# A change to a kernel

A Trainium2 kernel in raw Bass. Each change is traced through the code before it is run; then its result is given, and at the end why.

## The inputs

From the reference program:

~~~python
kernel_name = 'mk_gnn_preln_d1_gnn_r8_719f78'
~~~

The reference program's inputs, by name, type and shape:

~~~text
x: float32 [12500, 128]
src: int32 [212500]
dst: int32 [212500]
edge_attr_128: float32 [212500, 128]
edge_weight1: float32 [212500, 1]
L0_gnn_Wq: float32 [128, 128]
L0_gnn_bq: float32 [128]
L0_gnn_Wk: float32 [128, 128]
L0_gnn_bk: float32 [128]
L0_gnn_Wv: float32 [128, 128]
L0_gnn_bv: float32 [128]
L0_gnn_Wo: float32 [128, 128]
L0_gnn_bo: float32 [128]
L0_gnn_lam: float32 []
~~~

## The kernel

This version passes the check below. Parts that the changes do not touch are left out, as marked.

~~~python
# ... lines 1 to 3 stand in the diff
ALU = mybir.AluOpType
ACT = mybir.ActivationFunctionType
AX_X = mybir.AxisListType.X
F32 = mybir.dt.float32
I32 = mybir.dt.int32
BF16 = mybir.dt.bfloat16
P = 128
N, E, F = 12500, 212500, 128
H, D = 8, 16
# ... lines 13 to 19 left out
NCH = -(-E // (P * P))
T = NCH * P
EPAD = P * T
SUP = 16
NSUP = P // SUP
# ... lines 25 to 30 stand in the diff
W1 = P + 1
ROW = 3 * CH
BIG = 2.0 ** 100
NN = NT + 1
NCOL = NCH * NSUP
NQUAD = NCOL // QUAD
NGRP = NCOL * NG
# ... lines 38 to 40 left out
assert NCOL >= NN and NB * LB == NN and NB % 2 and NCOL % QUAD == 0 and SUP * H == P
def need(eng, sem, n):
    if not isinstance(n, int) or n > 0:
        eng.wait_ge(sem, n)
# ... lines 45 to 51 stand in the diff
    x_v = x.rearrange("(p t) f -> p (t f)", p=P)
    q_v = q_tab[0:NPAD, :].rearrange("(p t) f -> p (t f)", p=P)
    v_v = v_tab.rearrange("(p t) f -> p (t f)", p=P)
    out_v = out.rearrange("(p t) f -> p (t f)", p=P)
    state_u = state.rearrange("(u p r) k -> u p r k", p=P, r=SUP)
    with ExitStack() as ctx:
        def sb(name, shape, dt=F32):
            return ctx.enter_context(nc.sbuf_tensor(name, shape, dt))
        def sem(name):
            return ctx.enter_context(nc.semaphore(name))
        ident = sb("ident", [P, P])
# ... lines 63 to 69 stand in the diff
        bases = sb("bases", [1, T], I32)
        last_i = sb("last_i", [P, NT + 1], I32)
        has = sb("has", [P, NT])
        fix_i = sb("fix_i", [P, 1], I32)
# ... lines 74 to 78 left out
def node_pass(nc, env):
    ident, wk_sb, bk_col, heads, square_sb, first_f, nid, nidh = (env[k] for k in (
        "ident", "wk_sb", "bk_col", "heads", "square_sb", "first_f", "nid", "nidh"))
    bases, fix_i, whole_pen, cont_pen, pa_tab = (env[k] for k in (
        "bases", "fix_i", "whole_pen", "cont_pen", "pa_tab"))
    x_v, q_v, v_v, q_tab, dst_rows, dst_prev, dst_first, near_tab = (env[k] for k in (
        "x_v", "q_v", "v_v", "q_tab", "dst_rows", "dst_prev", "dst_first", "near_tab"))
    NLOAD = 11
    PARTS = (range(0, HALF // 2 + 1), range(HALF // 2 + 1, HALF))
    with ExitStack() as ctx:
        def sb(name, shape, dt=F32):
            return ctx.enter_context(nc.sbuf_tensor(name, shape, dt))
        def psum(name, shape):
            return ctx.enter_context(nc.psum_tensor(name, shape, F32))
        def sem(name):
            return ctx.enter_context(nc.semaphore(name))
        xs = sb("xs", [P, NT, F])
# ... lines 96 to 100 left out
        hb = sb("hb", [P, 2, HALF, F])
        hT = sb("hT", [P, 2, HALF, P])
        qs = sb("qs", [P, 2, HALF, F])
        vs = sb("vs", [P, 2, HALF, F])
        hT_ps = psum("hT_ps", [P, 2, 8, P])
        qv_ps = psum("qv_ps", [P, 8, 2 * F])
        dst_i = sb("dst_i", [P, 2, T], I32)
        dst_f = sb("dst_f", [P, T])
        prev_f = sb("prev_f", [P, T])
        same = sb("same", [P, T])
        first_i = sb("first_i", [P, T], I32)
        dist_sb = sb("dist_sb", [P, T])
        clipped = sb("clipped", [P, T])
        power = sb("power", [P, T])
# ... lines 115 to 118 left out
        wqv_sb = sb("wqv_sb", [P, 2 * F])
        bqv_sb = sb("bqv_sb", [P, 2 * F])
        zeros = sb("zeros", [P, F])
        rel = sb("rel", [P, T])
        rel2_i = sb("rel2_i", [P, T], I32)
        rel2 = power
        high_i, low_i = dst_i[:, 0, :], dst_i[:, 1, :]
        near = sb("near", [P, 5, T], BF16)
# ... lines 127 to 129 left out
        pa = sb("pa", [P, NCH, 2, W1])
        pen = pa[:, :, 0, 1:W1]
        att = pa[:, :, 1, 1:W1]
        def by_chunk(tile):
            return tile[:, :].rearrange("p (c i) -> p c i", i=P)
        consts = sem("consts")
# ... lines 136 to 162 left out
        near_out = sem("near_out")
# ... lines 164 to 166 left out
        def _(sp):
            def load(k, b):
                need(sp, stat_step, k - 1)
                sp.dma_start(xs[:, bass.ds(k * HALF, HALF), :].rearrange("p t f -> p (t f)"),
                             x_v[:, bass.ds(k * HALF * F, HALF * F)]).then_inc(x_in[b], 16)
            def store(k, b):
                sp.wait_ge(qv_copied, 2 * k + 2)
                sp.dma_start(q_v[:, bass.ds(k * HALF * F, HALF * F)], qs[:, b, :, :]).then_inc(q_out[b], 16)
                sp.dma_start(v_v[:, bass.ds(k * HALF * F, HALF * F)], vs[:, b, :, :]).then_inc(q_out[b], 16)
            load(0, 0)
            load(1, 1)
            sp.dma_start(ident[:, :], env["ident_in"]).then_inc(consts, 16)
            sp.dma_start(nid[:, :], env["iota_in"]).then_inc(consts, 16)
            sp.dma_start(wqv_sb[:, :], env["wqvT"]).then_inc(consts, 16)
            sp.dma_start(bqv_sb[:, :], env["bqv"].to_broadcast([P, 2 * F])).then_inc(consts, 16)
# ... lines 182 to 188 stand in the diff
            sp.dma_start(dst_i[:, 1, :], dst_prev).then_inc(dst_in, 16)
            sp.dma_start(first_i[:, :], dst_first[:, 0:T].to_broadcast([P, T])).then_inc(first_in, 16)
            load(2, 0)
            load(3, 1)
            sp.dma_start(bases[:, :], env["tile_first"]).then_inc(consts, 16)
# ... lines 194 to 199 left out
            for k in range(NSTEP - 6, NSTEP):
                store(k, k % 2)
            sp.wait_ge(zeros_ready, 1)
# ... lines 203 to 210 stand in the diff
            sp.dma_start(pa_tab[:, :, (A - 1) * W1:], pa[:, :, :, :].rearrange("p c k i -> p c (k i)")
                         ).then_inc(pa_out, 16)
            sp.wait_ge(near_out, 16 * 5)
            sp.wait_ge(pa_out, 16 * A)
# ... lines 215 to 217 left out
            sp.wait_ge(consts, 16 * NLOAD)
        @block.scalar
        def _(act):
            def spread(k, b):
                act.wait_ge(mv_ready, k + 1)
                nc.scalar.activation(sd[:, bass.ds(k * HALF, HALF)], mv[:, b, :, 1], ACT.Sqrt,
                                     bias=eps_sb[:, 0:1]).then_inc(sd_ready, 1)
            def norm_relu(k, b):
                act.wait_ge(nmr_ready, k + 1)
                for j in range(HALF):
                    n = bass.ds(k * HALF + j, 1)
# ... lines 229 to 231 left out
            def copy_turned(k, b):
                act.wait_ge(hT_ready, k + 1)
                need(act, qv_ready, 2 * k - 2)
                nc.scalar.copy(hT[:, b, :, :], hT_ps[:, b, 0:HALF, :]).then_inc(hT_copied, 1)
# ... lines 236 to 261 left out
        def _(pe):
            def turn(k, b):
                pe.wait_ge(h_ready, k + 1)
                need(pe, hT_copied, k - 1)
                for j in range(HALF):
                    t = nc.tensor.transpose(hT_ps[:, b, j, :], hb[:, b, j, :], ident[:, :])
                t.then_inc(hT_ready, 1)
            def project(k, b):
                pe.wait_ge(hT_copied, k + 1)
                for part, tiles in enumerate(PARTS):
                    need(pe, qv_copied, 2 * k - 1 + part)
# ... lines 273 to 275 left out
            pe.wait_ge(consts, 16 * NLOAD)
# ... lines 277 to 286 left out
        def _(pool):
            nc.gpsimd.memset(near[:, 3:5, :], 1.0).then_inc(near_ready, 1)
# ... lines 289 to 299 left out
            nc.gpsimd.tensor_copy(near[:, 2, :], rel[:, :]).then_inc(near_ready, 1)
            nc.gpsimd.tensor_tensor(rel2[:, :], rel[:, :], rel[:, :], ALU.mult).then_inc(pool_step, 1)
# ... lines 302 to 306 left out
            nc.gpsimd.tensor_copy(near[:, 0, :], high_i).then_inc(near_ready, 1)
            nc.gpsimd.tensor_copy(near[:, 1, :], low_i).then_inc(near_ready, 1)
        @block.vector
        def _(dve):
            nc.vector.memset(eps_sb[:, :], EPS).then_inc(made, 1)
            nc.vector.memset(zeros[:, :], 0.0).then_inc(zeros_ready, 1)
            def normalise(k, b):
# ... lines 314 to 317 left out
                nc.vector.scalar_tensor_tensor(out=nmr[:, n], in0=mv[:, b, :, 0], scalar=-1.0, in1=rstd[:, n],
                                               op0=ALU.mult, op1=ALU.mult).then_inc(nmr_ready, 1)
# ... lines 320 to 331 left out
            def take_qv(k, w, b):
                need(dve, q_out[b], 32 * w)
                for part, tiles in enumerate(PARTS):
                    dve.wait_ge(qv_ready, 2 * k + 1 + part)
                    j0, j1 = tiles[0], tiles[-1] + 1
                    for o, c0 in ((qs, 0), (vs, F)):
                        c = nc.vector.tensor_tensor(o[:, b, j0:j1, :], qv_ps[:, j0:j1, c0:c0 + F],
                                                    bqv_sb[:, None, c0:c0 + F].to_broadcast([P, j1 - j0, F]),
# ... lines 340 to 354 left out
            dve.wait_ge(consts, 16 * NLOAD)
            nc.vector.tensor_scalar(nidh[:, :], nid[:, 0:NCOL], 0.5, None, ALU.add)
# ... lines 357 to 362 left out
            nc.vector.tensor_scalar(pen, by_chunk(same), -1.0, BIG, ALU.add, ALU.mult).then_inc(step, 1)
            nc.vector.tensor_tensor(prev_f[:, :], dst_f[:, :], nfirst[:, 1:2].to_broadcast([P, T]), ALU.is_equal
# ... lines 365 to 369 left out
            nc.vector.tensor_scalar(nfirst[:, 2:3], nfirst[:, 0:1], float(T), -1.0, ALU.is_equal, ALU.add
# ... lines 371 to 373 left out
            nc.vector.scalar_tensor_tensor(out=whole_pen[:, :], in0=nfirst[:, 2:3], scalar=BIG, in1=cont_pen[:, :],
                                           op0=ALU.mult, op1=ALU.add).then_inc(step, 1)
# ... lines 376 to 382 left out
            nc.vector.scalar_tensor_tensor(out=at_f[:, 2:3], in0=at_f[:, 0:1], scalar=float(SUP),
                                           in1=nid[:, NCOL:NCOL + 1], op0=ALU.mult, op1=ALU.add).then_inc(step, 1)
            dve.wait_ge(step, 15)
            nc.vector.scalar_tensor_tensor(out=at_f[:, 0:1], in0=at_f[:, 1:2], scalar=float(P), in1=at_f[:, 2:3],
                                           op0=ALU.mult, op1=ALU.add).then_inc(step, 1)
# ... lines 388 to 401 left out
            nc.vector.tensor_tensor(att, by_chunk(power), by_chunk(keep), ALU.mult).then_inc(pa_ready, 1)
def edge_pass(nc, env):
    ident, wk_sb, bk_col, heads, square_sb, first_f, nid, nidh = (env[k] for k in (
        "ident", "wk_sb", "bk_col", "heads", "square_sb", "first_f", "nid", "nidh"))
    bases, last_i, has, fix_i, whole_pen, cont_pen = (env[k] for k in (
# ... lines 407 to 413 stand in the diff
        def psum(name, shape):
            return ctx.enter_context(nc.psum_tensor(name, shape, F32))
        def sem(name):
# ... lines 417 to 425 stand in the diff
        prod = sb("prod", [P, 2, A, GRP * P])
        terms = sb("terms", [P, 4, A, W1])
        sums = sb("sums", [P, 2, 3, A, W1])
        diffs = sb("diffs", [P, 2, A, P])
        shifted = sb("shifted", [P, A, P])
        held = sb("held", [P, NSUP, 3, A])
        rows = sb("rows", [P, 2, SUP, ROW])
        sign_out = sb("sign_out", [P, T], BF16)
        signs = sb("signs", [P, NCOL])
# ... lines 435 to 437 left out
        cnt = sb("cnt", [P, NN])
        last_f = sb("last_f", [P, NN])
        edge_i = sb("edge_i", [P, 4, NT], I32)
# ... lines 441 to 447 stand in the diff
        open_ = part_of(5 * P, 3, W1)
        diff, fac, scaled = (part_of(5 * P + 3 * W1 + 2 * P * k, 2, P) for k in range(3))
        carry_t = onehot[0:CH, 0, 0:3 * P].rearrange("p (k n) -> p k n", k=3)
        pens = sb("pens", [P, 2, CH])
        carry = sb("carry", [P, 3, CH])
        fix = sb("fix", [P, 3, CH])
        best = sb("best", [P, CH])
        cdiff = sb("cdiff", [P, 2, CH])
        cfac = sb("cfac", [P, 2, CH])
        part = sb("part", [P, 2, 2, CH])
# ... lines 458 to 467 stand in the diff
        pa_in = [sem(f"pa_in{q}") for q in range(QUAD)]
        q_in = [sem(f"q_in{r}") for r in range(RING)]
        window_in = [sem(f"window_in{r}") for r in range(RING)]
        squares_ready = sem("squares_ready")
# ... lines 472 to 474 left out
        qd_ready = sem("qd_ready")
        qd_copied = sem("qd_copied")
# ... lines 477 to 489 left out
        rows_ready = sem("rows_ready")
# ... lines 491 to 523 left out
        def exists(h, q, m):
            return not (isinstance(h, int) and not 0 <= NG * (QUAD * h + q) + m < NGRP)
        def slot(q, m):
            return (NG * q + m) % RING, (NG * q + m) // RING
        def scanned(h, q):
            return None if isinstance(h, int) and QUAD * h + q < 1 else QUAD * h + q - 1
        @block.sync
        def _(sp):
            def unit(h, q):
                u = QUAD * h + q
                need(sp, qs_turned, NG * (u - QUAD + 1))
# ... lines 535 to 543 stand in the diff
                for g in range(NG):
                    r, _ = slot(q, g)
                    _, base = nc.values_load_multi_w_load_instructions(
                        bases[0:1, bass.ds(u * SUP + g * GRP, GRP)], engines=(mybir.EngineType.SP,),
# ... lines 548 to 554 stand in the diff
                                 [SUP, H, (A + 1) * W1])).then_inc(pa_in[q], 16)
            over_units(sp, unit)
            for b in range(2):
                sp.wait_ge(rows_out[b], 16 * (NCOL // 2))
            sp.dma_start(ends_rows[:, :, :].rearrange("p k c -> p (k c)"), state_u[NCOL - NSUP:NCOL, P - 1, :, :]
# ... lines 560 to 562 left out
        def _(pool):
            def unit(h, q):
                u = QUAD * h + q
                pool.wait_ge(idx_in[q], 16 * (h + 1))
                for g in range(NG):
                    r, _ = slot(q, g)
                    need(pool, qs_turned, NG * u + g - RING + 1)
                    pool.sem_inc(pool_turns, 1)
                    for j in range(GRP):
                        pool.indirect_dma_start(
                            out=qsrc[:, r, j, :], out_offset=None, in_=q_tab,
                            in_offset=bass.IndirectOffsetOnAxis(
                                ap=idx_sb[:, q, g * GRP + j:g * GRP + j + 1], axis=0)
                        ).then_inc(q_in[r], 16)
            over_units(pool, unit)
            def batch(m, b):
                need(pool, rows_used, m - 1)
                nc.gpsimd.tensor_copy(tile_b[:, b, :], tile_i[:, bass.ds(m * LB, LB)]).then_inc(tiles_copied, 1)
                pool.wait_ge(tiles_copied, m + 1)
                pool.sem_inc(pool_turns, 1)
                for j in range(LB):
                    pool.indirect_dma_start(out=rows_i[:, b, j * P:(j + 1) * P], out_offset=None, in_=dst_rows,
                                            in_offset=bass.IndirectOffsetOnAxis(ap=tile_b[:, b, j:j + 1], axis=0)
                                            ).then_inc(rows_in[b], 16)
            pool.wait_ge(tiles_ready, 1)
            for b in range(2):
                pool.wait_ge(k_ready, NG * (NCOL - QUAD + 1 + b))
# ... lines 590 to 593 left out
            for b in range(2):
                pool.wait_ge(rows_out[b], 16 * (NCOL // 2))
            pool.indirect_dma_start(out=fix[:, :, :].rearrange("p k c -> p (k c)"), out_offset=None, in_=state,
                                    in_offset=bass.IndirectOffsetOnAxis(ap=fix_i[:, 0:1], axis=0)
# ... lines 598 to 600 left out
            pool.indirect_dma_start(out=state, out_offset=bass.IndirectOffsetOnAxis(ap=fix_i[:, 0:1], axis=0),
# ... lines 602 to 605 left out
        def _(pe):
            def sums_of_heads(h, q, m):
                n = NG * (QUAD * h + q) + m
                g = m % NG
                pe.wait_ge(prods_ready, n + 1)
                if g == 0:
                    need(pe, logits_copied, QUAD * h + q + m // NG)
                for j in range(GRP):
                    t = nc.tensor.matmul(lg_ps[2 * SUP * j:2 * SUP * (j + 1), 0:A * P], heads[:, g, :],
                                         prod[:, m % 2, :, j * P:(j + 1) * P], start=g == 0, stop=g == NG - 1)
                t.then_inc(heads_summed, 1)
            def squares(h, q, m):
                n = NG * (QUAD * h + q) + m
                p, g = (q + m // NG) % QUAD, m % NG
# ... lines 620 to 628 stand in the diff
                if g == 0:
                    pe.wait_ge(ea_in[p], 16 * (h + (q + m // NG) // QUAD + 1))
                need(pe, k_copied, n)
                nc.tensor.matmul(k_ps[:, :], wk_sb[:, :], ea_sb[:, p, g * GRP * P:(g + 1) * GRP * P],
                                 start=True, stop=True).then_inc(k_ready, 1)
            def pick(h, q, m):
                n = NG * (QUAD * h + q) + m
                r, w = slot(q, m)
# ... lines 637 to 645 stand in the diff
                r, w = slot(q, m)
                need(pe, prods_ready, n - 1)
                pe.wait_ge(q_in[r], 16 * GRP * (2 * h + w + 1))
                for j in range(GRP):
                    t = nc.tensor.transpose(qs_ps[:, m % 2, j * P:(j + 1) * P], qsrc[:, r, j, :], ident[:, :])
                t.then_inc(qs_turned, 1)
            def turn_sums(v, b, k):
                if k == 0:
# ... lines 654 to 662 stand in the diff
                v = scanned(h, q)
                for g in range(NG):
                    if exists(h, q, g - 1):
                        sums_of_heads(h, q, g - 1)
                    if exists(h, q, g + 2):
                        squares(h, q, g + 2)
                    if exists(h, q, g + 1):
# ... lines 670 to 678 stand in the diff
            squares(0, 0, 1)
            keys(0, 0, 0)
            pick(0, 0, 0)
# ... lines 682 to 684 left out
            turn_sums(NCOL - 2, 0, 1)
            turn_sums(NCOL - 2, 0, 2)
            for k in range(3):
                turn_sums(NCOL - 1, 1, k)
            pe.wait_ge(ends_in, 16)
            pe.wait_ge(pens_ready, 2)
# ... lines 691 to 697 stand in the diff
                t = nc.tensor.transpose(sq_ps[:, k * CH:(k + 1) * CH], carry_t[:, k, :], ident[0:CH, 0:CH])
            t.then_inc(carry_turned, 1)
        @block.scalar
        def _(act):
            def pick_mask(h, q, m):
                n = NG * (QUAD * h + q) + m
                act.wait_ge(squares_ready, n + 1)
                need(act, qd_ready, n - 1)
                nc.scalar.activation(onehot[:, m % 2, :], sq_ps[:, :], ACT.Relu, bias=1.0, scale=-1.0
                                     ).then_inc(onehot_ready, 1)
            def take_k(h, q, m):
                n = NG * (QUAD * h + q) + m
                act.wait_ge(k_ready, n + 1)
                need(act, prods_ready, n - 1)
                nc.scalar.activation(kq[:, m % 2, 0, :], k_ps[:, :], ACT.Identity, bias=bk_col[:, 0:1]
                                     ).then_inc(k_copied, 1)
# ... lines 714 to 720 stand in the diff
                                     scale=-1.0, accum_out=signs[:, bass.ds(u, 1)]).then_inc(signs_ready, 1)
            def take_logits(v):
                act.wait_ge(heads_summed, NG * (v + 1))
                need(act, sums_ready, v)
                nc.scalar.copy(terms[:, 1, :, 1:W1], lg_ps[:, 0:A * P].rearrange("p (a i) -> p a i", a=A)
                               ).then_inc(logits_copied, 1)
                need(act, held_ready, v - 1)
                nc.scalar.copy(terms[:, 1:4, :, 0], held[:, bass.ds(v % NSUP, 1), :, :].rearrange("p s k a -> p (s k) a")
                               ).then_inc(terms_ready, 1)
            def exps(v):
                act.wait_ge(diffs_ready, v + 1)
                nc.scalar.activation(terms[:, 0:3:2, :, 1:W1], diffs[:, :, :, :], ACT.Exp, scale=SCALE
                                     ).then_inc(exps_ready, 1)
            def take_rows(v, b, k):
                act.wait_ge(sums_turned, 3 * v + k + 1)
# ... lines 736 to 742 stand in the diff
                               sums[:, b, :, :, P]).then_inc(held_ready, 1)
            def store(v, b):
                act.wait_ge(rows_ready, 3 * (v + 1))
# ... lines 746 to 754 stand in the diff
                for g in range(NG):
                    if exists(h, q, g + 2):
                        pick_mask(h, q, g + 2)
# ... lines 758 to 771 stand in the diff
                        take_rows(v, 1 - q % 2, 0)
            act.wait_ge(ones_ready, 3)
            pick_mask(0, 0, 0)
            pick_mask(0, 0, 1)
            take_k(0, 0, 0)
# ... lines 777 to 785 stand in the diff
            act.wait_ge(cdiff_ready, 1)
            nc.scalar.activation(cfac[:, :, :], cdiff[:, :, :], ACT.Exp, scale=SCALE).then_inc(cfac_ready, 1)
            for b in range(2):
                act.wait_ge(rows_out[b], 16 * (NCOL // 2))
        @block.vector
        def _(dve):
# ... lines 792 to 794 left out
            def products(h, q, g):
                n = NG * (QUAD * h + q) + g
                dve.wait_ge(qs_turned, n + 1)
                dve.wait_ge(k_copied, n + 1)
                dve.wait_ge(qd_copied, n + 1)
                need(dve, heads_summed, n - 1)
                nc.vector.tensor_tensor(prod[:, g % 2, 0:2, :],
                                        qs_ps[:, g % 2, :].unsqueeze(1).to_broadcast([P, 2, GRP * P]),
                                        kq[:, g % 2, :, :], ALU.mult)
                nc.vector.tensor_tensor(prod[:, g % 2, 2, :], kq[:, g % 2, 0, :], kq[:, g % 2, 1, :], ALU.mult
                                        ).then_inc(prods_ready, 1)
            def running_max(v, p, n, b):
                dve.wait_ge(terms_ready, v + 1)
                dve.wait_ge(pa_in[p], 16 * n)
                need(dve, sums_turned, 3 * (v - 1))
                need(dve, held_ready, v - 1)
                pen = pa_sb[:, p, 0:A, :]
                nc.vector.tensor_tensor_scan(sums[:, b, 0, :, :].rearrange("p a i -> p (a i)"),
# ... lines 813 to 816 left out
                nc.vector.tensor_tensor(shifted[:, :, :], sums[:, b, 0, :, 0:P],
                                        pen[:, :, 1:W1], ALU.add).then_inc(shift_ready, 1)
                nc.vector.tensor_tensor(diffs[:, 1, :, :], terms[:, 1, :, 1:W1], sums[:, b, 0, :, 1:W1], ALU.subtract)
                dve.wait_ge(shift_ready, v + 1)
                nc.vector.tensor_tensor(diffs[:, 0, :, :], shifted[:, :, :], sums[:, b, 0, :, 1:W1], ALU.subtract
                                        ).then_inc(diffs_ready, 1)
            def running_sums(v, p, b):
                dve.wait_ge(exps_ready, v + 1)
                nc.vector.tensor_tensor(terms[:, 3, :, 1:W1], terms[:, 2, :, 1:W1],
                                        pa_sb[:, p, A, 1:W1].unsqueeze(1).to_broadcast([P, A, P]), ALU.mult
                                        ).then_inc(weighted_ready, 1)
                dve.wait_ge(weighted_ready, v + 1)
                for k in (1, 2):
                    s = nc.vector.tensor_tensor_scan(sums[:, b, k, :, :].rearrange("p a i -> p (a i)"),
                                                     terms[:, 0, :, :].rearrange("p a i -> p (a i)"),
                                                     terms[:, k + 1, :, :].rearrange("p a i -> p (a i)"), 0.0,
                                                     ALU.mult, ALU.add)
                s.then_inc(sums_ready, 1)
            def find_tiles():
                dve.wait_ge(signs_ready, NN)
                nc.vector.tensor_scalar(last_f[:, :], signs[:, 0:NN], 0.5, T // 2 - 1.0, ALU.mult, ALU.add
# ... lines 838 to 842 left out
            def unit(h, q):
                v = scanned(h, q)
                if isinstance(h, int) and QUAD * h + q == NCOL - 2:
                    find_tiles()
                p, n = (q - 1) % QUAD, h + (q + QUAD - 1) // QUAD
                for g in range(NG):
                    products(h, q, g)
                    if g == 1 and v is not None:
                        running_max(v, p, n, 1 - q % 2)
                    if g == 3 and v is not None:
                        running_sums(v, p, 1 - q % 2)
            over_units(dve, unit)
            running_max(NCOL - 1, QUAD - 1, NQUAD, 1)
            running_sums(NCOL - 1, QUAD - 1, 1)
            le = prod[:, 0, :, :].rearrange("p a n -> p (a n)")[:, 0:LB * P].rearrange("p (l i) -> p l i", i=P)
            def count(m):
                b = m % 2
                dve.wait_ge(rows_in[b], 16 * LB * (m // 2 + 1))
                need(dve, rows_used, m)
                nc.vector.tensor_tensor(le, rows_i[:, b, :].rearrange("p (l i) -> p l i", i=P),
                                        nid[:, m * LB:(m + 1) * LB].unsqueeze(2).to_broadcast([P, LB, P]), ALU.is_le
                                        ).then_inc(le_ready, 1)
                dve.wait_ge(le_ready, m + 1)
                nc.vector.tensor_reduce(cnt[:, m * LB:(m + 1) * LB], le, AX_X, ALU.add).then_inc(rows_used, 1)
# ... lines 867 to 873 stand in the diff
                                             ).then_inc(join_step, 1)
                dve.wait_ge(join_step, 2)
                nc.vector.tensor_tensor(diff[:, 0, :], open_[:, 0, 0:P], ends[:, 3, :], ALU.add
                                        ).then_inc(join_step, 1)
                nc.vector.tensor_tensor(diff[:, 1, :], ends[:, 0, :], open_[:, 0, 1:W1], ALU.subtract)
                dve.wait_ge(join_step, 3)
                nc.vector.tensor_tensor(diff[:, 0, :], diff[:, 0, :], open_[:, 0, 1:W1], ALU.subtract
                                        ).then_inc(diff_ready, 1)
                dve.wait_ge(fac_ready, 1)
                for k in range(2):
                    m = nc.vector.tensor_tensor(scaled[:, k, :], ends[:, 1 + k, :], fac[:, 1, :], ALU.mult)
                m.then_inc(join_step, 1)
                dve.wait_ge(join_step, 4)
                for k in range(2):
                    m = nc.vector.tensor_tensor_scan(open_[:, 1 + k, 1:W1], fac[:, 0, :], scaled[:, k, :], 0.0,
                                                     ALU.mult, ALU.add)
                m.then_inc(join_step, 1)
                dve.wait_ge(join_step, 5)
                nc.vector.tensor_tensor(carry_t[:, 0, :], open_[:, 0, 0:P], ends[:, 4, :], ALU.add
# ... lines 893 to 896 left out
                nc.vector.tensor_copy(carry[:, :, :], sq_ps[:, 0:ROW].rearrange("p (k c) -> p k c", k=3)
                                      ).then_inc(join_step, 1)
            def join_fix():
# ... lines 900 to 907 left out
                for k in range(2):
                    nc.vector.tensor_tensor(part[:, k, 0, :], carry[:, 1 + k, :], cfac[:, 0, :], ALU.mult)
                    m = nc.vector.tensor_tensor(part[:, k, 1, :], fix[:, 1 + k, :], cfac[:, 1, :], ALU.mult)
# ... lines 911 to 915 left out
            def place(m0, m1):
                n = [edge_f[:, k, m0:m1] for k in range(8)]
                e_i, low_i, row_i, four_i = (edge_i[:, k, m0:m1] for k in range(4))
                at, low, tile, row, over, four, left, sofar = n
                dve.wait_ge(step, 3)
                nc.vector.tensor_scalar(at, last_f[:, m0 + 1:m1 + 1], -1.0, 0.0, ALU.add, ALU.max
                                        ).then_inc(edge_step, 1)
                dve.wait_ge(edge_step, 1)
                nc.vector.tensor_copy(e_i, at).then_inc(edge_step, 1)
# ... lines 925 to 929 left out
                nc.vector.tensor_tensor(tile, at, low, ALU.subtract).then_inc(edge_step, 1)
                dve.wait_ge(edge_step, 5)
                nc.vector.tensor_scalar(row, tile, 1.0 / (P * NCH), 0.5 / NCH - 0.5, ALU.mult, ALU.add
# ... lines 933 to 938 left out
                nc.vector.scalar_tensor_tensor(out=left, in0=row, scalar=-float(T), in1=tile, op0=ALU.mult, op1=ALU.add
                                               ).then_inc(edge_step, 1)
                dve.wait_ge(edge_step, 9)
                nc.vector.tensor_scalar(over, left, float(T), None, ALU.is_ge).then_inc(edge_step, 1)
                dve.wait_ge(edge_step, 10)
                nc.vector.tensor_tensor(row, row, over, ALU.add).then_inc(edge_step, 1)
                nc.vector.scalar_tensor_tensor(out=left, in0=over, scalar=-float(T), in1=left, op0=ALU.mult,
# ... lines 946 to 949 left out
                nc.vector.tensor_scalar(four_i, row_i, SUP - 1, None, ALU.bitwise_and).then_inc(edge_step, 1)
# ... lines 951 to 963 left out
                nc.vector.tensor_copy(last_i[:, m0 + 1:m1 + 1], at).then_inc(edge_step, 1)
            nc.vector.tensor_copy(pens[:, 0, :], whole_pen[:, 0:1].to_broadcast([P, CH])).then_inc(pens_ready, 1)
            nc.vector.tensor_copy(pens[:, 1, :], cont_pen[:, 0:1].to_broadcast([P, CH])).then_inc(pens_ready, 1)
# ... lines 967 to 977 left out
            nc.vector.scalar_tensor_tensor(out=last_f[:, :], in0=tile_f[:, :], scalar=float(P), in1=cnt[:, :],
                                           op0=ALU.mult, op1=ALU.add).then_inc(step, 1)
# ... lines 980 to 982 left out
def out_pass(nc, env):
    ident, last_i, has, state, x_v, v_v, out_v = (env[k] for k in (
        "ident", "last_i", "has", "state", "x_v", "v_v", "out_v"))
    with ExitStack() as ctx:
        def sb(name, shape, dt=F32):
            return ctx.enter_context(nc.sbuf_tensor(name, shape, dt))
        def psum(name, shape):
            return ctx.enter_context(nc.psum_tensor(name, shape, F32))
# ... lines 991 to 1025 left out
        def _(sp):
            def load(w):
                for b in range(2):
                    k = 2 * w + b
                    need(sp, res_ready, k - 1)
                    sp.dma_start(xs[:, b, :, :], x_v[:, bass.ds(k * HALF * F, HALF * F)]).then_inc(in_sem[b], 16)
                    sp.dma_start(vs[:, b, :, :], v_v[:, bass.ds(k * HALF * F, HALF * F)]).then_inc(in_sem[b], 16)
            sp.dma_start(wo_sb[:, :], env["woT"]).then_inc(wo_in, 16)
            sp.dma_start(bo_sb[:, :], env["bo"].to_broadcast([P, F])).then_inc(wo_in, 16)
# ... lines 1035 to 1071 left out
        def _(act):
            def copy(k, b):
                act.wait_ge(hvT_ready, k + 1)
                nc.scalar.copy(hvT[:, b, :, :], hT_ps[:, b, 0:HALF, :]).then_inc(hvT_copied, 1)
            def store(k, b):
                act.wait_ge(res_ready, k + 1)
                act.dma_start(out_v[:, bass.ds(k * HALF * F, HALF * F)], res[:, b, :, :]).then_inc(res_out[b], 16)
# ... lines 1079 to 1081 left out
            with act.Fori(1, NSTEP // 2) as w:
                copy(2 * w, 0)
                store(2 * w - 1, 1)
                copy(2 * w + 1, 1)
# ... lines 1086 to 1090 left out
        def _(dve):
            def hand_over(k, b):
                nc.vector.tensor_copy(last_b[:, b, :], last_i[:, bass.ds(k * HALF + 1, HALF)]
                                      ).then_inc(batch_ready, 1)
            def scores(k, w, b):
# ... lines 1096 to 1098 left out
                nc.vector.tensor_tensor(ratio[:, :, :], st[:, b, :, 2, :], rden[:, :, :], ALU.mult
# ... lines 1100 to 1104 left out
                nc.vector.tensor_tensor(score_m[:, :, :], score[:, :, :],
                                        has[:, bass.ds(k * HALF, HALF)].unsqueeze(2).to_broadcast([P, HALF, H]),
                                        ALU.mult).then_inc(step[3], 1)
                dve.wait_ge(step[3], k + 1)
                dve.wait_ge(in_sem[b], 32 * (w + 1))
                nc.vector.tensor_tensor(hv[:, b, :, :].rearrange("p t (h d) -> p (t h) d", h=H),
                                        vs[:, b, :, :].rearrange("p t (h d) -> p (t h) d", h=H),
                                        score_m[:, :, :].rearrange("p t h -> p (t h)").unsqueeze(2).to_broadcast(
                                            [P, HALF * H, D]),
                                        ALU.mult).then_inc(hv_ready, 1)
            def finish(k, w, b):
                dve.wait_ge(z_ready, k + 1)
                nc.vector.tensor_tensor(z[:, :, :], z_ps[:, b, 0:HALF, :],
                                        bo_sb[:, None, :].to_broadcast([P, HALF, F]), ALU.add).then_inc(z_step, 1)
                dve.wait_ge(z_step, k + 1)
                nc.vector.scalar_tensor_tensor(out=y[:, :, :], in0=z[:, :, :], scalar=SLOPE, in1=z[:, :, :],
                                               op0=ALU.mult, op1=ALU.max).then_inc(y_step, 1)
                dve.wait_ge(y_step, k + 1)
                need(dve, res_out[b], 16 * w)
# ... lines 1124 to 1144 left out
def kernel(**inputs):
    import ml_dtypes
    import numpy as np
    import concourse.bacc as bacc
    from concourse.bass_utils import run_bass_kernel_spmd
    def padded(a, rows, value):
        tail = np.full((rows - a.shape[0],) + a.shape[1:], value, a.dtype)
        return np.concatenate([a, tail])
    g = {k: np.asarray(v) for k, v in inputs.items()}
    src = padded(g["src"], EPAD, 0)
# ... lines 1155 to 1160 stand in the diff
    arrays = {
        "x": padded(g["x"], NPAD, 0),
        "idx": by_unit(src).transpose(3, 0, 4, 2, 1).reshape(NCOL, P, SUP),
        "dst_rows": dst.reshape(P * NCH, P),
        "dst_prev": before.reshape(P, T),
        "dst_first": dst[::P].reshape(1, T),
        "tile_first": by_unit(dst)[..., 0].transpose(3, 0, 2, 1).reshape(1, T),
        "ea": ea.reshape(NCH * NSUP, F, SUP * P),
        "dist": padded(g["edge_weight1"], EPAD, 1).reshape(P, T),
        "wqvT": np.concatenate([g["L0_gnn_Wq"].T, g["L0_gnn_Wv"].T], axis=1),
        "bqv": np.concatenate([g["L0_gnn_bq"], g["L0_gnn_bv"]]).reshape(1, 2 * F),
        "wkT": g["L0_gnn_Wk"].T,
        "bk": g["L0_gnn_bk"].reshape(F, 1),
        "woT": g["L0_gnn_Wo"].T,
        "bo": g["L0_gnn_bo"].reshape(1, F),
        "lam": g["L0_gnn_lam"].reshape(1, 1),
# ... lines 1177 to 1183 stand in the diff
    nc = bacc.Bacc("TRN2", target_bir_lowering=False, num_devices=1)
    feeds, args = {}, []
    for name, a in arrays.items():
        a = np.ascontiguousarray(a)
        feeds[f"in_{name}"] = a
        args.append(nc.dram_tensor(f"in_{name}", a.shape, mybir.dt.from_np(a.dtype), kind="ExternalInput").ap())
    args.append(nc.dram_tensor("out_0", (NPAD, F), F32, kind="ExternalOutput").ap())
# ... lines 1191 to 1193 left out
~~~

## The check

Each version is built for the chip and then run in the instruction-level simulator with its race detector on. The run must end, and the outputs must be finite and agree with the reference within bounds. A version can fail by a data race, a semaphore race, a deadlock, NaN or inf, wrong values, a read of memory that it has not written, or a refusal by the build. The simulator fills memory that was never written with NaN and refuses most reads of bytes that still belong to an earlier tile. The race detector takes semaphore waits and drains, with what follows from them, as order. Queue order serves between TensorE's matmuls and transposes, except in the row-tile case below; on another engine it does not order a compute instruction's write after an earlier compute instruction's read, whatever the distance. It also counts as data races, when nothing orders them, two engines on one PSUM bank and 32-partition quadrant, reads included; two matmuls from different row tiles of one tiling mode into one bank and quadrant; and two Pool instructions in which different Q7 cores both read or both write the same 16 partitions, the cores being counted from each operand's start partition. A wait on an engine's compute instruction covers its earlier compute instructions. Most reads of SBUF or PSUM bytes last written under another tensor's name are refused, padding included.

## Change 1, to the kernel above

~~~diff
--- before.py
+++ after.py
@@ -1,3 +1,4 @@
+import itertools
 from contextlib import ExitStack
 import concourse.bass as bass
 from concourse import mybir
@@ -25,6 +26,9 @@
 GRP = 4
 NG = SUP // GRP
 QUAD = 4
+SLOT = 2
+WIDE = GRP // SLOT
+KP = P // SLOT
 RING = 2 * NG
 A = 3
 CH = A * H
@@ -45,7 +49,7 @@
 def gnn_kernel(nc, x, idx, dst_rows, dst_prev, dst_first, tile_first, ea, dist, wqvT, bqv, wkT, bk, woT, bo, lam,
                ident_in, iota_in, square_in, heads_in, out):
     q_tab = nc.dram_tensor("q_tab", (NPAD + P, F), F32, kind="Internal").ap()
-    near_tab = nc.dram_tensor("near_tab", (5, EPAD), BF16, kind="Internal").ap()
+    near_tab = nc.dram_tensor("near_tab", (NSUP * SLOT, 5, WIDE * NG, T), BF16, kind="Internal").ap()
     v_tab = nc.dram_tensor("v_tab", (NPAD, F), F32, kind="Internal").ap()
     pa_tab = nc.dram_tensor("pa_tab", (P, NCH, (A + 1) * W1), F32, kind="Internal").ap()
     state = nc.dram_tensor("state", (EPAD, ROW), F32, kind="Internal").ap()
@@ -63,7 +67,7 @@
         wk_sb = sb("wk_sb", [P, F])
         bk_col = sb("bk_col", [P, 1])
         heads = sb("heads", [P, NG, 2 * SUP])
-        square_sb = sb("square_sb", [5, P], BF16)
+        square_sb = sb("square_sb", [5 * SLOT, SLOT, P], BF16)
         first_f = sb("first_f", [P, T])
         nid = sb("nid", [P, NCOL + 1])
         nidh = sb("nidh", [P, NCOL])
@@ -182,7 +186,7 @@
             sp.dma_start(wk_sb[:, :], env["wkT"]).then_inc(consts, 16)
             sp.dma_start(bk_col[:, :], env["bk"]).then_inc(consts, 16)
             sp.dma_start(heads[:, :, :].rearrange("p g m -> p (g m)"), env["heads_in"]).then_inc(consts, 16)
-            sp.dma_start(square_sb[:, :], env["square_in"]).then_inc(consts, 16)
+            sp.dma_start(square_sb[:, :, :].rearrange("k s p -> k (s p)"), env["square_in"]).then_inc(consts, 16)
             sp.dma_start(lam_sb[:, :], env["lam"].to_broadcast([P, 1])).then_inc(consts, 16)
             sp.dma_start(dist_sb[:, :], env["dist"]).then_inc(consts, 16)
             sp.dma_start(dst_i[:, 0, :], dst_rows.rearrange("(p c) i -> p (c i)", p=P)).then_inc(dst_in, 16)
@@ -203,8 +207,7 @@
             sp.dma_start(q_tab[NPAD:NPAD + P, :], zeros[:, :]).then_inc(zeros_out, 16)
             sp.wait_ge(near_ready, 4)
             for j in range(5):
-                sp.dma_start(near_tab[j:j + 1, :].rearrange("o (p t) -> (o p) t", p=P), near[:, j, :]
-                             ).then_inc(near_out, 16)
+                sp.dma_start(near_tab[:, j, :, :], near[:, j, :]).then_inc(near_out, 16)
             sp.wait_ge(pa_ready, 3)
             for a in range(A - 1):
                 sp.dma_start(pa_tab[:, :, a * W1:(a + 1) * W1], pa[:, :, 0, :]).then_inc(pa_out, 16)
@@ -407,7 +410,7 @@
         "bases", "last_i", "has", "fix_i", "whole_pen", "cont_pen"))
     q_tab, idx, ea, state, state_u, near_tab, pa_tab, dst_rows = (env[k] for k in (
         "q_tab", "idx", "ea", "state", "state_u", "near_tab", "pa_tab", "dst_rows"))
-    near_v = near_tab.rearrange("j (p t) -> j p t", p=P)
+    near_v = near_tab.rearrange("(s h) k w t -> s (h k) w t", h=SLOT)
     with ExitStack() as ctx:
         def sb(name, shape, dt=F32):
             return ctx.enter_context(nc.sbuf_tensor(name, shape, dt))
@@ -417,9 +420,9 @@
             return ctx.enter_context(nc.semaphore(name))
         ea_sb = sb("ea_sb", [P, QUAD, SUP * P])
         idx_sb = sb("idx_sb", [P, QUAD, SUP], I32)
-        near_sb = sb("near_sb", [5, QUAD, SUP * P], BF16)
+        near_sb = sb("near_sb", [5 * SLOT, QUAD, WIDE * NG, P], BF16)
         pa_sb = sb("pa_sb", [P, QUAD, A + 1, W1])
-        window = sb("window", [P, RING, GRP, F])
+        window = sb("window", [P, RING, WIDE, SLOT, F])
         onehot = sb("onehot", [P, 2, GRP * P])
         qsrc = sb("qsrc", [P, RING, GRP, F])
         kq = sb("kq", [P, 2, 2, GRP * P])
@@ -441,7 +444,7 @@
         edge_f = sb("edge_f", [P, 8, NT])
         ends_rows = sb("ends_rows", [P, 3, CH])
         rows_i = ea_sb[:, 0:2, 0:LB * P].bitcast(I32)
-        flat = window[0:CH, :, :, :].rearrange("p g j f -> p (g j f)")
+        flat = window[0:CH, :, :, :, :].rearrange("p g j s f -> p (g j s f)")
         def part_of(at, k, n):
             return flat[:, at:at + k * n].rearrange("p (k n) -> p k n", k=k)
         ends = part_of(0, 5, P)
@@ -458,10 +461,10 @@
         fixed = sb("fixed", [P, 3, CH])
         sq_ps = psum("sq_ps", [P, GRP * P])
         k_ps = psum("k_ps", [P, GRP * P])
-        qd_ps = psum("qd_ps", [P, GRP * P])
+        qd_ps = psum("qd_ps", [P, SLOT, 2 * WIDE, P])
         qs_ps = psum("qs_ps", [P, 2, GRP * P])
         lg_ps = psum("lg_ps", [P, 4 * P])
-        t_ps = psum("t_ps", [P, 2, 4 * P])
+        t_ps = psum("t_ps", [P, 4 * P])
         idx_in = [sem(f"idx_in{q}") for q in range(QUAD)]
         near_in = [sem(f"near_in{q}") for q in range(QUAD)]
         ea_in = [sem(f"ea_in{q}") for q in range(QUAD)]
@@ -535,9 +538,9 @@
                 sp.dma_start(idx_sb[:, q, :], idx[bass.ds(u, 1), :, :].rearrange("a p n -> (a p) n")
                              ).then_inc(idx_in[q], 16)
                 need(sp, squares_ready, NG * (u - QUAD + 1))
-                sp.dma_start(near_sb[:, q, :].rearrange("j (r i) -> j r i", r=SUP),
-                             near_v[:, bass.ds(u % NSUP * SUP, SUP), bass.ds(u // NSUP * P, P)]
-                             ).then_inc(near_in[q], 16)
+                sp.dma_start(near_sb[:, q, :, :],
+                             near_v[bass.ds(u % NSUP, 1), :, :, bass.ds(u // NSUP * P, P)].rearrange(
+                                 "o k w i -> (o k) w i")).then_inc(near_in[q], 16)
                 need(sp, k_ready, NG * (u - QUAD + 1))
                 sp.dma_start(ea_sb[:, q, :], ea[bass.ds(u, 1), :, :].rearrange("a p n -> (a p) n")
                              ).then_inc(ea_in[q], 16)
@@ -548,7 +551,10 @@
                         min_val=0, max_val=N, skip_runtime_bounds_check_because="dst is a node's number")
                     need(sp, qd_ready, NG * u + g - RING + 1)
                     for j in range(GRP):
-                        sp.dma_start(window[:, r, j, :], q_tab[bass.ds(base[j], P), :]).then_inc(window_in[r], 16)
+                        half, w = j // WIDE, j % WIDE
+                        sp.dma_start(window[half * KP:(half + 1) * KP, r, w, :, :],
+                                     q_tab[bass.ds(base[j], P), :].rearrange("(p s) f -> p s f", s=SLOT)
+                                     ).then_inc(window_in[r], 16)
                 need(sp, weighted_ready, u - QUAD + 1)
                 sp.dma_start(pa_sb[:, q, :, :].rearrange("p k i -> p (k i)"),
                              pa_tab[bass.ds(u % NSUP * SUP, SUP), bass.ds(u // NSUP, 1), :].to_broadcast(
@@ -620,9 +626,12 @@
                 if g == 0:
                     pe.wait_ge(near_in[p], 16 * (h + (q + m // NG) // QUAD + 1))
                 need(pe, onehot_ready, n)
-                nc.tensor.matmul(sq_ps[:, :], square_sb[:, :],
-                                 near_sb[:, p, :].rearrange("j (a g i) -> j g a i", g=NG, i=P)[:, g, :, :],
-                                 start=True, stop=True).then_inc(squares_ready, 1)
+                for s in range(SLOT):
+                    t = nc.tensor.matmul(sq_ps[:, :].rearrange("p (w s i) -> p w s i", w=WIDE, i=P)[:, :, s, :],
+                                         square_sb[:, s, :],
+                                         near_sb[:, p, :, :].rearrange("k (w g) i -> k g w i", g=NG)[:, g, :, :],
+                                         start=True, stop=True)
+                t.then_inc(squares_ready, 1)
             def keys(h, q, m):
                 n = NG * (QUAD * h + q) + m
                 p, g = (q + m // NG) % QUAD, m % NG
@@ -637,9 +646,12 @@
                 pe.wait_ge(window_in[r], 16 * GRP * (2 * h + w + 1))
                 need(pe, qd_copied, n)
                 pe.wait_ge(onehot_ready, n + 1)
-                for j in range(GRP):
-                    t = nc.tensor.matmul(qd_ps[:, j * P:(j + 1) * P], window[:, r, j, :],
-                                         onehot[:, m % 2, j * P:(j + 1) * P], start=True, stop=True)
+                for w_, s in itertools.product(range(WIDE), range(SLOT)):
+                    for half in range(SLOT):
+                        k = slice(half * KP, (half + 1) * KP)
+                        at = (w_ * SLOT + s) * P
+                        t = nc.tensor.matmul(qd_ps[:, half, w_, :], window[k, r, w_, s, :],
+                                             onehot[k, m % 2, at:at + P], start=s == 0, stop=s == SLOT - 1)
                 t.then_inc(qd_ready, 1)
             def turn(h, q, m):
                 n = NG * (QUAD * h + q) + m
@@ -654,9 +666,9 @@
                     pe.wait_ge(max_ready, v + 1)
                 else:
                     pe.wait_ge(sums_ready, v + 1)
-                need(pe, rows_ready, 3 * v + k - 1)
+                need(pe, rows_ready, 3 * v + k)
                 for a in range(A):
-                    t = nc.tensor.transpose(t_ps[:, (b + k) % 2, a * P:(a + 1) * P], sums[:, b, k, a, 1:W1],
+                    t = nc.tensor.transpose(t_ps[:, a * P:(a + 1) * P], sums[:, b, k, a, 1:W1],
                                             ident[:, :])
                 t.then_inc(sums_turned, 1)
             def unit(h, q):
@@ -670,9 +682,8 @@
                         keys(h, q, g + 1)
                         pick(h, q, g + 1)
                         turn(h, q, g + 1)
-                    if g == 0 and v is not None and (not isinstance(v, int) or v > 0):
-                        turn_sums(v - 1, q % 2, 1)
-                        turn_sums(v - 1, q % 2, 2)
+                    if g in (0, 1) and v is not None and (not isinstance(v, int) or v > 0):
+                        turn_sums(v - 1, q % 2, 1 + g)
                     if g == 2 and v is not None:
                         turn_sums(v, 1 - q % 2, 0)
             squares(0, 0, 0)
@@ -691,7 +702,7 @@
             for k in range(3):
                 nc.tensor.transpose(k_ps[0:CH, k * P:(k + 1) * P], ends_rows[:, k, :], ident[:, :])
             for k in range(2):
-                t = nc.tensor.transpose(qd_ps[0:CH, k * P:(k + 1) * P], pens[:, k, :], ident[:, :])
+                t = nc.tensor.transpose(qd_ps[0:CH, 0, k, :], pens[:, k, :], ident[:, :])
             t.then_inc(ends_turned, 1)
             pe.wait_ge(carry_ready, 3)
             for k in range(3):
@@ -714,7 +725,9 @@
             def take_qd(h, q, m):
                 n = NG * (QUAD * h + q) + m
                 act.wait_ge(qd_ready, n + 1)
-                nc.scalar.copy(kq[:, m % 2, 1, :], qd_ps[:, :]).then_inc(qd_copied, 1)
+                nc.scalar.copy(kq[:, m % 2, 1, :].rearrange("p (h w i) -> p h w i", h=SLOT, w=WIDE),
+                               qd_ps[:, :, 0:WIDE, :]
+                               ).then_inc(qd_copied, 1)
             def count_tiles(u):
                 need(act, signs_ready, u)
                 nc.scalar.activation(sign_out[:, :], first_f[:, :], ACT.Sign, bias=nidh[:, bass.ds(u, 1)],
@@ -736,7 +749,7 @@
                 if k == 0:
                     need(act, rows_out[b], 16 * (v // 2))
                 nc.scalar.copy(rows[:, b, :, k * CH:(k + 1) * CH].rearrange("p r (a h) -> p a r h", a=A),
-                               t_ps[:, (b + k) % 2, 0:A * P].rearrange("p (a r h) -> p a r h", a=A, h=H)
+                               t_ps[:, 0:A * P].rearrange("p (a r h) -> p a r h", a=A, h=H)
                                ).then_inc(rows_ready, 1)
             def hold(v, b):
                 nc.scalar.copy(held[:, bass.ds(v % NSUP, 1), :, :].rearrange("p s k a -> p (s k) a"),
@@ -746,9 +759,8 @@
                 act.dma_start(state_u[bass.ds(v, 1), :, :, :].rearrange("u p r k -> (u p) (r k)"),
                               rows[:, b, :, :].rearrange("p r k -> p (r k)")).then_inc(rows_out[b], 16)
             def finish_unit(v, b):
-                take_rows(v, b, 1)
+                take_rows(v, b, 2)
                 hold(v, b)
-                take_rows(v, b, 2)
                 store(v, b)
             def unit(h, q):
                 v = scanned(h, q)
@@ -758,14 +770,15 @@
                     if exists(h, q, g + 1):
                         take_k(h, q, g + 1)
                         take_qd(h, q, g + 1)
+                    done = v is not None and (not isinstance(v, int) or v > 0)
                     if g == 0 and v is not None:
                         take_logits(v)
                     if g == 1:
-                        if v is not None and (not isinstance(v, int) or v > 0):
-                            finish_unit(v - 1, q % 2)
-                        else:
-                            pass
+                        if done:
+                            take_rows(v - 1, q % 2, 1)
                         count_tiles(QUAD * h + q)
+                    if g == 2 and done:
+                        finish_unit(v - 1, q % 2)
                     if g == 2 and v is not None:
                         exps(v)
                     if g == 3 and v is not None:
@@ -777,9 +790,11 @@
             take_qd(0, 0, 0)
             over_units(act, unit)
             take_logits(NCOL - 1)
+            take_rows(NCOL - 2, 0, 1)
             finish_unit(NCOL - 2, 0)
             exps(NCOL - 1)
             take_rows(NCOL - 1, 1, 0)
+            take_rows(NCOL - 1, 1, 1)
             finish_unit(NCOL - 1, 1)
             act.wait_ge(diff_ready, 1)
             nc.scalar.activation(fac, diff, ACT.Exp, scale=SCALE).then_inc(fac_ready, 1)
@@ -867,7 +882,7 @@
             def join_ends():
                 dve.wait_ge(ends_turned, 1)
                 nc.vector.tensor_copy(ends[:, 0:3, :], k_ps[0:CH, 0:3 * P].rearrange("p (k n) -> p k n", k=3))
-                nc.vector.tensor_copy(ends[:, 3:5, :], qd_ps[0:CH, 0:2 * P].rearrange("p (k n) -> p k n", k=2)
+                nc.vector.tensor_copy(ends[:, 3:5, :], qd_ps[0:CH, 0, 0:2, :]
                                       ).then_inc(join_step, 1)
                 dve.wait_ge(join_step, 1)
                 nc.vector.tensor_tensor_scan(open_[:, 0, 1:W1], ends[:, 3, :], ends[:, 0, :], -BIG, ALU.add, ALU.max
@@ -1155,6 +1170,12 @@
     dst = padded(g["dst"], EPAD, N)
     before = np.concatenate([np.full(1, -1, dst.dtype), dst[:-1]])
     one, at = np.ones(P, np.int64), np.arange(P)
+    def squares_of(p):
+        blocks = np.zeros((SLOT, 5, SLOT, SLOT, KP), np.int64)
+        for half, s in itertools.product(range(SLOT), range(SLOT)):
+            n = SLOT * p + s
+            blocks[half, :, s, half, :] = [one[:KP], one[:KP], -2 * n, n * n // 256 * 256, n * n % 256]
+        return blocks.reshape(5 * SLOT, SLOT * P).astype(ml_dtypes.bfloat16)
     def by_unit(a):
         return a.reshape((NSUP, GRP, NG, NCH, P) + a.shape[1:])
     ea = by_unit(padded(g["edge_attr_128"], EPAD, 0)).transpose(3, 0, 5, 2, 1, 4)
@@ -1177,7 +1198,7 @@
         "ident": np.eye(P, dtype=np.float32),
         "iota": np.concatenate([np.arange(P)[:, None] * NT + np.arange(-1, NCOL - 1)[None, :],
                                 (at // SUP * P * SUP + at % SUP)[:, None]], axis=1).astype(np.float32),
-        "square": np.stack([one, one, -2 * one * at, at * at // 256 * 256, at * at % 256]).astype(ml_dtypes.bfloat16),
+        "square": squares_of(at[:KP]),
         "heads": (at[:, None, None] // D + H * np.arange(NG)[None, :, None] == np.arange(2 * SUP)).astype(
             np.float32).reshape(P, NG * 2 * SUP),
     }
~~~

### Trace

1. Hunks in order.
   - Constants: `SLOT=2`, `WIDE=2`, `KP=64`; `itertools` is imported.
   - `near_tab` becomes (16, 5, 8, T) and its five stores are rewritten.
   - `square_sb` becomes [10, 2, 128].
   - `near_v`, `near_sb` [10, 4, 8, 128] and `window` [P, 8, 2, 2, F] are reshaped; `flat` follows.
   - PSUM: `qd_ps` grows to [P, 2, 4, 128] and `t_ps` shrinks to [P, 512].
   - Near load and window loads are rewritten.
   - `squares` is two matmuls; `pick` is eight matmuls with K=64.
   - `turn_sums` gets a tighter wait and is spread over g=0,1.
   - Tail transposes and `join_ends` index `qd_ps` anew.
   - `take_qd`, `take_rows`, `finish_unit`, the ACT unit and the ACT tail are rearranged.
   - Host: `squares_of`.

2. Space. PSUM in 2 KiB banks: sq 1, k 1, qd 2 (2·4·128·4 = 4096 B), qs 2, lg 1, t 1, so 8 of 8. In that order `qd_ps` starts at 4096 B, on a bank edge. SBUF: `near_sb` falls from 16 KiB to 8 KiB per partition, `square_sb` rises by 256 B, `window` is the same size. It fits.

3. Near data. NCH=13, T=1664. The store `near_tab[:, j, :, :]` is [16, 8, T] against `near[:, j, :]` [128, T], so partition p lands at (p//8, p%8). Is the unequal shape legal? The unchanged `pa_sb` load pairs [16, 8, 516] with 128 SBUF partitions, and the SBUF side here keeps partitions in dim 0. Unit u takes tiles r = 0..15 of rows 16·(u%8)+r. The old split `(a g i)` gives r = 4a+g; with a = 2·half+w, r = 8·half+4w+g. The new read at `u % NSUP` gives h = half and second index 4w+g, the same tile. The merge `(h k)` is regular: the h step 5·8·T is five k steps. All ten rows of `near_sb` are written by one DMA, +16, as `near_in` expects; `near_out` still gets 5·16.

4. Squares. `blocks[half, :, s, half, :]` has shape (5, 64): rows of half feed only output partitions of half, with n = 2p+s. Against rows high, low, rel, 1, 1 the sum is rel² − 2n·rel + n². For n=127 the parts are −254, 16128 and 1, all exact in bf16 (16128 = 63·256). Each matmul writes `[:, :, s, :]`, 256 columns; s=0 and s=1 cover all 512. Does the second `start=True` harm the first? By the Trainium skill's PSUM page it clears bits over the bank, never data, and neither output accumulates further. Both use the same rows, so one row tile. `squares_ready` rises once, on the second.

5. Window. Tile j=3 goes to half 1, w=1: partitions 64..127, slot [r, 1, :, :], row p holds q_tab[base+2p+s]. Four DMAs cover disjoint bytes, 64 per group, matching `16 * GRP`. The reuse wait `qd_ready` is kept.

6. Pick. For half 0: w0s0 start, w0s1 add, w1s0 start, w1s1 add. The w1s0 start clears the bank's bits after w0 is finished, so w0 loses nothing. Columns `at = (w_*2+s)*128` match the (w, s, i) layout of `sq_ps`, hence of `onehot`. Summing over p and s gives the row base+rel. Do row tiles 0 and 64 meet in a bank? The output `qd_ps[:, half, w_, :]` puts half 0 in one bank and half 1 in the next. So no conflict. Does one increment on the last half-1 matmul cover half 0? The check says a wait covers the engine's earlier instructions, and the TensorE page says matmuls complete in program order. Operands at partitions 0 and 64 with K=64, M=128, N=128 are legal.

7. `take_qd` reads [P, 2, 2, 128] over two banks, all written, into (h w i) order, i.e. j = 2h+w, the order of keys and `qs_ps`. The next pick holds `need(pe, qd_copied, n)`, so ACT and PE do not share a bank at once. `join_ends` reads `qd_ps[0:CH, 0, 0:2, :]`, exactly what the two transposes wrote. Those come after `ends_in`, which follows `rows_out` of all units, beyond every pick and copy.

8. Single `t_ps`. `need(pe, rows_ready, 3 * v + k)` demands every previous copy. `rows_ready` order in ACT is (v−1,1), (v−1,2), (v,0), the same as PE's. No overlap.

9. Is there a cycle? Middle unit, v=u−1.
   - PE g=0 ends with turn_sums(v−1,1), needing 3(v−1)+1: take_rows(v−1,0), ACT g=3 of the unit before.
   - PE g=1 issues squares(3), keys(2), pick(2), turn(2), then needs 3(v−1)+2. ACT at g=1 needs squares(3), keys(2) and pick(2) of those, and `prods_ready` for products(0), before take_rows(v−1,1), so it gets there.
   - PE g=2 issues squares(4), keys(3), pick(3), then needs rows_ready 3v. ACT g=2 does pick_mask(4), take_k(3), take_qd(3), finish_unit(v−1), which supplies it.
   - `exps` then waits for running_max in DVE g=1, whose `terms_ready` came at ACT g=0. PE g=3's sums_of_heads(2) needs products(2), after running_max, whose inputs came at ACT g=1.
   
   No cycle.

10. First trips: u=1, v=0: `done` is false and PE skips likewise; turn_sums(0,0) needs 0. u=2: turn_sums(0,1) needs 1, given at ACT g=3 of u=1. Last: NCOL=104; ACT copies (102,1), (102,2), (103,0), (103,1), (103,2), the order of PE's tail. Lines 682–684 are left out, the one PE gap there.

11. `hold` has no wait of its own. It now follows take_rows(v,2), whose `sums_turned` wait implies `sums_ready`. running_max(v+1) overwrites that sums buffer only after `held_ready` ≥ v. take_logits(v) asks `held_ready` v−1, met by the unit before. The ACT write of `held` after its earlier read is ordered through `terms_ready`, the scan, PE and `sums_turned`. `store` waits for `rows_ready` 3(v+1).

12. Weighing. No fault was found. The riskiest new access is the pair of concurrent row tiles writing `qd_ps`, closed by `qd_ps[:, half, w_, :]` giving each its own bank; next is the single `t_ps`, closed by `need(pe, rows_ready, 3 * v + k)`. The forecast is a pass, with residual doubt over the builder's handling of the new access patterns and the unseen tail lines.

Verdict before the run: it passes the check (chance of passing: 85 in 100).

### Result

The version passed the check. It also gave the right result on a Trainium2 chip.

## Why change 1 passed

A near version failed with a data race:

~~~text
PsumBankConflict: PSUM bank conflict (core 0): Activation READ(q_ps) and the earlier PE WRITE(q_ps) both use PSUM bank 2, partitions 0-31, and nothing orders them: the earlier instruction is PE instruction #210 and engine Activation is only synchronized with PE instructions through #209.
Prior Instruction I-3848 :  PE Matmult wait:S[q_in0]>=64 out=[dt.float32@q_ps_set+256:[[2048, 128], [1, 128]]] in=[dt.float32@ident_set:[[128, 128], [1, 128]], dt.float32@qsrc_set:[[4096, 128], [1, 128]]] start_tensor_calc=True stop_tensor_calc=True is_transpose=True tile_size=(128, 128) tile_position=(0, 0) 
[cut]
~~~

From that version to this one (the hunks that bear on the fault; 3 others are left out):

~~~diff
--- before.py
+++ after.py
@@ -462,5 +462,6 @@
         sq_ps = psum("sq_ps", [P, GRP * P])
         k_ps = psum("k_ps", [P, GRP * P])
-        q_ps = psum("q_ps", [P, GRP, 4, P])
+        qd_ps = psum("qd_ps", [P, SLOT, 2 * WIDE, P])
+        qs_ps = psum("qs_ps", [P, 2, GRP * P])
         lg_ps = psum("lg_ps", [P, 4 * P])
         t_ps = psum("t_ps", [P, 4 * P])
@@ -644,5 +645,5 @@
                 r, w = slot(q, m)
                 pe.wait_ge(window_in[r], 16 * GRP * (2 * h + w + 1))
-                need(pe, qd_copied, n - 1)
+                need(pe, qd_copied, n)
                 pe.wait_ge(onehot_ready, n + 1)
                 for w_, s in itertools.product(range(WIDE), range(SLOT)):
@@ -650,5 +651,5 @@
                         k = slice(half * KP, (half + 1) * KP)
                         at = (w_ * SLOT + s) * P
-                        t = nc.tensor.matmul(q_ps[:, half * WIDE + w_, m % 2, :], window[k, r, w_, s, :],
+                        t = nc.tensor.matmul(qd_ps[:, half, w_, :], window[k, r, w_, s, :],
                                              onehot[k, m % 2, at:at + P], start=s == 0, stop=s == SLOT - 1)
                 t.then_inc(qd_ready, 1)
@@ -659,5 +660,5 @@
                 pe.wait_ge(q_in[r], 16 * GRP * (2 * h + w + 1))
                 for j in range(GRP):
-                    t = nc.tensor.transpose(q_ps[:, j, 2 + m % 2, :], qsrc[:, r, j, :], ident[:, :])
+                    t = nc.tensor.transpose(qs_ps[:, m % 2, j * P:(j + 1) * P], qsrc[:, r, j, :], ident[:, :])
                 t.then_inc(qs_turned, 1)
             def turn_sums(v, b, k):
@@ -725,5 +726,6 @@
                 n = NG * (QUAD * h + q) + m
                 act.wait_ge(qd_ready, n + 1)
-                nc.scalar.copy(kq[:, m % 2, 1, :].rearrange("p (j i) -> p j i", j=GRP), q_ps[:, :, m % 2, :]
+                nc.scalar.copy(kq[:, m % 2, 1, :].rearrange("p (h w i) -> p h w i", h=SLOT, w=WIDE),
+                               qd_ps[:, :, 0:WIDE, :]
                                ).then_inc(qd_copied, 1)
             def count_tiles(u):
~~~

The easy place to break is the PSUM bank layout around `pick`, `turn` and `take_qd`. PE issues `turn` straight after `pick`, while ACT has waited only on `qd_ready`, which `pick`'s last matmul raises.

In the near version `q_ps = psum("q_ps", [P, GRP, 4, P])` gave each bank two pick slots and two transpose slots. ACT read `q_ps[:, :, m % 2, :]` over all four banks. The message shows it: the transpose, PE #210, writes at `+256`, which is slot 2 of bank 2. ACT is synchronised only through #209, likely `pick`'s last matmul. The columns differ, but the bank and quadrant are the same, and the check counts that as a race. The Trainium skill's PSUM page says a different address in the same bank and quadrant still collides on the chip.

Here `qd_ps` and `qs_ps` are separate tensors. With `sq_ps` and `k_ps` in banks 0 and 1, they take banks 2–3 and 4–5. ACT reads only the first pair while `turn` writes the second. With the pick slots now single, `need(pe, qd_copied, n)` holds the next `pick` until the copy is done. `qd_ps[:, half, w_, :]` also gives each row tile its own bank.

The trace in hindsight. The forecast was right. Step 2's separate banks and step 7's `need(pe, qd_copied, n)` decided it. Step 7 tested ACT's read against the next `pick`; it never set that read against the transposes of `turn`, the pair that failed in the near version.

One step is false. Step 11: "running_max(v+1) overwrites that sums buffer only after `held_ready` ≥ v". The buffers alternate, so running_max(v+2) overwrites it, after `held_ready` reaches v+1, which `hold(v)` supplies; the ordering still holds.

Step 10 left lines 682–684 unseen. The result settles the doubts of step 12 over the new access patterns and those tail lines.

To carry over. When PSUM tensors are merged or reshaped, list for each bank and 32-partition quadrant which engine may read it while PE issues its next writes there; disjoint columns do not separate them, so each such pair needs its own bank or quadrant, or a wait.
